# A change to a kernel

A Trainium2 kernel in Tile. Each change is traced through the code before it is run; then its result is given, and at the end why.

## The kernel

This version passes the check below. Parts that the changes do not touch are left out, as marked.

~~~python
from contextlib import ExitStack
import concourse.bass as bass
import concourse.tile as tile
from concourse import mybir
from concourse._compat import with_exitstack
from concourse.masks import make_identity
FP = mybir.dt.float32
BF = mybir.dt.bfloat16
I32 = mybir.dt.int32
U32 = mybir.dt.uint32
AF = mybir.ActivationFunctionType
ALU = mybir.AluOpType
# ... lines 13 to 17 left out
NT = H * W
# ... lines 19 to 21 left out
NCH = NT // N
# ... lines 23 to 28 left out
ET = DI // P
# ... lines 30 to 35 left out
ORDERED = {getattr(mybir.EngineType, e) for e in ("PE", "Activation", "DVE", "Pool", "SP")}
# ... lines 37 to 74 left out
def layer_norm(cx, pool, new_psum, src, dst, mul=None, rest=0, centred=False):
# ... lines 76 to 86 left out
    yield "PE"
# ... lines 88 to 97 left out
    for at in range(1 + rest):
# ... lines 99 to 103 left out
    for at in range(1 + rest):
# ... lines 105 to 132 left out
def conv_phase(cx, xT, w1, w3, w5, temp, qd, kd, vd, uk, uv):
# ... lines 134 to 137 left out
    with ExitStack() as ctx:
# ... lines 139 to 160 left out
        edges = {k: one.tile([P, 9, 6, TX], FP, name=f"edge{i}") for i, k in enumerate((0, 1, "q"))}
# ... lines 162 to 335 left out
        at = {"load": 0, "job": 0, "used": 0}
# ... lines 337 to 384 left out
        def transform_out(kind, pad, r0):
# ... lines 386 to 398 left out
            for n, fs in enumerate(f):
# ... lines 400 to 440 left out
        def norm_sums():
# ... lines 442 to 447 left out
            for j, (a, _, _, _) in enumerate(chunks):
# ... lines 449 to 452 left out
        def norm_inverse(chunks, ps):
# ... lines 454 to 459 left out
            for j, (_, kind, t, _) in enumerate(chunks):
# ... lines 461 to 493 left out
        with tc.manual_schedule(engines=ORDERED):
# ... lines 495 to 498 left out
            stats = one.tile([P, CT, NCH, 6], FP, name="stats")
            for t in range(CT):
                for c in range(NCH):
# ... lines 502 to 572 left out
            for n, (kind, half, t) in enumerate(units):
# ... lines 574 to 662 left out
class Group:
    def __init__(self, c, t, oT):
        self.c, self.t, self.oT = c, t, oT
        self.last = (c, t) == (NCH - 1, CT - 1)
def attention_phase(cx, early, xT, wproj, qd, kd, vd, x1d, ud):
    nc, tc = cx.nc, cx.tc
    with ExitStack() as ctx:
# ... lines 670 to 695 left out
        def project(c, oT):
# ... lines 697 to 711 left out
            if c == NCH - 1:
# ... lines 713 to 770 left out
        for c in range(NCH):
            q_t = q_next
            if c + 1 < NCH:
                q_next = load_q(c + 1)
            oT = op.tile([P, CT, N], FP, name="oT", tag="oT")
            for t in range(CT):
                g, sums = Group(c, t, oT), None
                for kb in range(NB):
# ... lines 779 to 806 left out
                    if (c, t, kb) == (NCH - 2, 1, 12):
# ... lines 808 to 812 left out
        for task in queue + [project(NCH - 1, oT)]:
            drain(task)
def general_attention_phase(cx, xT, wproj, over, qs, qd, kd, vd, md, x1d, ud):
# ... lines 816 to 822 left out
    with ExitStack() as ctx:
# ... lines 824 to 859 left out
        def maxima(p):
# ... lines 861 to 870 left out
            for b in range(NB):
                if b % 4 == 0 and b // 4 + 1 < NCH:
                    load_q(b // 4 + 1)
                part = sm.tile([P, 2, NCH], FP, name="part", tag="part")
                for kc in range(NCH):
# ... lines 876 to 882 left out
                    if kc == NCH - 1:
# ... lines 884 to 923 left out
        for p in range(4):
# ... lines 925 to 928 left out
            for c in range(NCH):
                if c + 1 < NCH:
# ... lines 931 to 964 left out
def mamba_phase(cx, early, w_in, w_x, w_out, w1, w2, x1d, ud, bcd, dtd, x2d, u2d, usum):
    nc, tc = cx.nc, cx.tc
    with ExitStack() as ctx:
        one = ctx.enter_context(tc.tile_pool(name="c_one", bufs=1))
        pr = ctx.enter_context(tc.tile_pool(name="c_pr", bufs=2))
        sp = ctx.enter_context(tc.tile_pool(name="c_sp", bufs=1))
        bcp = ctx.enter_context(tc.tile_pool(name="c_bc", bufs=5))
        dtp = ctx.enter_context(tc.tile_pool(name="c_dt", bufs=3))
        up = ctx.enter_context(tc.tile_pool(name="c_u", bufs=3))
        hp = ctx.enter_context(tc.tile_pool(name="c_h", bufs=4))
        ip = ctx.enter_context(tc.tile_pool(name="c_i", bufs=2))
        tl = ctx.enter_context(tc.tile_pool(name="c_tl", bufs=1))
        pda = ctx.enter_context(tc.tile_pool(name="c_pda", bufs=2, space=PSUM))
        py = ctx.enter_context(tc.tile_pool(name="c_py", bufs=1, space=PSUM))
        pmm = ctx.enter_context(tc.tile_pool(name="c_pmm", bufs=2, space=PSUM))
        ptl = ctx.enter_context(tc.tile_pool(name="c_ptl", bufs=1, space=PSUM))
        win, wx, wout, aneg, halo, state, taps = [], [], [], [], [], [], []
        halos = one.tile([P, 2, ET, 3], FP, name="halos")
        nc.gpsimd.memset(halos, 0.0)
        odd = one.tile([P, 2], FP, name="odd")
        nc.vector.tensor_reduce(odd, cx.ident.rearrange("p (a b) -> p b a", b=2), AX.X, ALU.add)
        nc.vector.tensor_scalar(odd[:, 1:2], odd[:, 1:2], 1e33, None, ALU.mult)
        nc.vector.memset(odd[:, 0:1], 0.0)
        for d in range(2):
            for lst, have, src, shape, nm in (
                (win, early.win, w_in, [P, CT, 2 * DI], "win"), (wx, early.wx, w_x, [P, ET, DR + 2 * DS], "wx"),
                (wout, None, w_out, [P, ET, C], "wout"),
            ):
                if d == 0 and have is not None:
                    lst.append(have)
                    continue
                t_ = one.tile(shape, FP, name=f"{nm}{d}")
                nc.sync.dma_start(out=t_, in_=src[d])
                lst.append(t_)
            aneg.append(one.tile([P, ET * DS], FP, name=f"aneg{d}"))
            halo.append(halos[:, d])
            st = one.tile([P, DI // 32, SQ], FP, name=f"state{d}")
            nc.vector.memset(st, 0.0)
            state.append(st)
            if d == 0:
                taps.append(early.taps)
                continue
            tp = one.tile([P, ET * 4, P], FP, name=f"taps{d}")
            diagonals(cx, tp, d)
            taps.append(tp)
        wdt = early.wdt
        w1s = one.tile([P, CT, 2 * C], FP, name="w1s")
        nc.sync.dma_start(out=w1s, in_=w1)
        w2s = one.tile([P, FT, C], FP, name="w2s")
        nc.sync.dma_start(out=w2s, in_=w2)
        skip = [one.tile([P, ET, P], FP, name=f"skip{d}") for d in range(2)]
        for d in range(2):
            for e in range(ET):
                nc.vector.tensor_scalar(
                    skip[d][:, e, :].rearrange("q (j p) -> q j p", j=4), cx.ident.rearrange("q (p j) -> q j p", j=4),
                    cx.col(f"dp{d}", e), None, ALU.mult,
                )
        b1c = one.tile([P, FT], FP, name="b1c")
        nc.vector.tensor_scalar(b1c, cx.col("b1", 0, FT), 0.01, None, ALU.mult)
        def mm_psum():
            return pmm.tile([P, N], FP, name="mm", tag="mm")
        def tl_psum():
            return ptl.tile([P, N], FP, name="tl", tag="tl")
        def in_proj(d, u, e):
            ps = mm_psum()
            for t in range(CT):
                nc.tensor.matmul(
                    ps, win[d][:, t, P * e : P * e + P], u[:, t, ::-1] if d else u[:, t, :],
                    start=t == 0, stop=t == CT - 1,
                )
            return ps
        def load_u(i):
            c, d = divmod(i, 2)
            u = early.new_u()
            nc.sync.dma_start(out=u, in_=ud[NCH - 1 - c if d else c])
            gots[i] = {"u": u}
        def in_pair(q, e):
            return [in_proj(q % 2, gots[q]["u"], e), in_proj(q % 2, gots[q]["u"], e + 1)]
        def few():
            return sp.tile([P, N], FP, name="few", tag="few", bufs=3)
        def prepare(q):
# ... lines 1046 to 1056 stand in the diff
            nc.scalar.copy(halo[d], xp[:, :, N : N + 3])
            for _ in range(4):
                yield
            xc = None
            for e in range(ET + 1):
                if e > 0:
                    xc = got["xc"] = xc or pr.tile([P, ET, N], FP, name="xc", tag="xc")
                    nc.scalar.activation(xc[:, e - 1, :], ps, AF.Identity, bias=cx.col(f"convb{d}", e - 1))
                if e < ET:
                    ps = mm_psum()
                    for k in range(4):
                        nc.tensor.matmul(
                            ps, taps[d][:, 4 * e + k, :], xp[:, e, k : k + N], start=k == 0, stop=k == 3
                        )
                yield
            nc.scalar.activation(xc, xc, AF.Silu)
            yield
            ps = mm_psum()
            nx = DR + 2 * DS
            for e in range(ET):
                nc.tensor.matmul(ps[0:nx, :], wx[d][:, e, :], xc[:, e, :], start=e == 0, stop=e == ET - 1)
            yield
            xd = few()[0:nx, :]
            nc.scalar.copy(xd, ps[0:nx, :])
            at = 0 if d else DR
            nc.sync.dma_start(out=bcd[q], in_=xd[at : at + 2 * DS, :])
            yield
            r = slice(32 * d, 32 * d + DR)
            ex = dt = None
            for e in range(ET + 1):
                if e > 0:
                    ex = early.wide("ex")[:, :, 0:N] if e == 1 else ex
                    dt = dt or sp.tile([P, ET, N], FP, name="dt", tag="dt")
                    nc.scalar.activation(ex[:, e - 1, :], ps, AF.Abs, bias=cx.col(f"dtb{d}", e - 1))
                    nc.scalar.activation(dt[:, e - 1, :], ps, AF.Relu, bias=cx.col(f"dtb{d}", e - 1))
                if e < ET:
                    ps = mm_psum()
                    nc.tensor.matmul(ps, wdt[r, P * e : P * e + P], xd[r, :], start=True, stop=True)
                yield
            nc.scalar.activation(ex, ex, AF.Exp, scale=-1.0)
            yield
            rds, sums = {}, {}
            for e in range(ET + 2):
                if e < ET:
                    rd = rds[e] = few()
                    nc.scalar.activation(rd, ex[:, e, :], AF.Identity, scale=-1.0, bias=-1.0)
                    nc.scalar.add(rd, rd, 1.0)
                if e > 1:
                    nc.scalar.copy(dt[:, e - 2, :], sums.pop(e - 2))
                if 0 < e <= ET:
                    ps = sums[e - 1] = mm_psum()
                    for v, x in enumerate((rds.pop(e - 1), ex[:, e - 1, :], dt[:, e - 1, :])):
# ... lines 1109 to 1129 stand in the diff
            if v == 0:
                eng.tensor_tensor(dt[:, e, :], dt[:, e, :], ex[:, e, :], ALU.add)
                if q < 2:
                    return
                if e == 0:
                    firsts[q] = ip.tile([P, ET], FP, name="first", tag="first", bufs=1)
                nc.gpsimd.tensor_tensor(firsts[q][:, e : e + 1], dt[:, e, 0:1], odd[:, 0:1], ALU.add)
                if e % 2:
                    first_rows[q, e // 2] = cx.rows.tile([P, 2], FP, name="first_row", tag="first_row", bufs=2)
                    nc.sync.dma_start(out=first_rows[q, e // 2], in_=firsts[q][:, e - 1 : e + 1])
            else:
                x = few()
                eng.tensor_tensor(x, dt[:, e, :], xc[:, e, :], ALU.mult)
                eng.tensor_tensor(dt[:, e, 0:1], dt[:, e, 0:1], odd[:, 1:2], ALU.add)
                for w, piece in enumerate((dt[:, e, :], x)):
                    nc.sync.dma_start(out=dtd[2 * q + w][e].rearrange("p j n -> (p j) n"), in_=piece)
        def load_first(q, h):
            t_ = got_first[q, h] = ip.tile([P, 4, 2], FP, name="first_r", tag="first_r", bufs=1)
            rows = first_rows.pop((q, h)).rearrange("(c j) e -> c (j e)", j=4)
            nc.sync.dma_start(out=t_.rearrange("p j e -> p (j e)"), in_=rows[:, None].to_broadcast([32, 4, 8]))
        def carry(q, h, part):
            tiles = slice(2 * h, 2 * h + 2)
            if part == 0:
                x = brought[q, h] = ip.tile([P, 2, 2, SQ], FP, name="brought", tag="in")
                first = got_first.pop((q, h)).rearrange("p (a b) e -> p e a b", b=2)[:, :, :, 1]
                a = aneg[q % 2].rearrange("p (e a b k) -> p e a b k", e=ET, a=2, b=2)[:, tiles, :, 1, :]
                nc.gpsimd.tensor_tensor(x, a, first[..., None].to_broadcast([P, 2, 2, SQ]), ALU.mult)
            elif part == 1:
                nc.scalar.activation(brought[q, h], brought[q, h], AF.Exp)
            else:
                old = state[q % 2].rearrange("p (e a b) k -> p e a b k", a=2, b=2)[:, tiles, :, 1, :]
                nc.gpsimd.tensor_tensor(brought[q, h], brought[q, h], old, ALU.mult)
        def load_bc(i, k):
            tiles = []
            for nm, r in (("b", 0), ("c", DS)):
                t_ = bcp.tile([P, N], FP, name=nm, tag=nm)
                rows = bcd[i][r : r + DS, :].rearrange("(s k) n -> k s n", s=4)[k]
                nc.sync.dma_start(out=t_, in_=rows[None].to_broadcast([32, 4, N]))
                tiles.append(t_)
            bcs[i, k] = tiles
        def load_dt(i, e, j):
            tiles = []
            for v, nm in enumerate(("dtr", "dtxr")):
                t_ = dtp.tile([P, 2, N], FP, name=nm, tag=nm)
                rows = dtd[2 * i + v][e, :, j : j + 2, :].rearrange("p j n -> p (j n)")
                nc.sync.dma_start(
                    out=t_.rearrange("p j n -> p (j n)"), in_=rows[:, None].to_broadcast([32, 4, 2 * N])
                )
                tiles.append(t_)
            dts[i, e, j] = tiles
        def output(i):
            c, d = divmod(i, 2)
            g = gots[i]["xc"]
            if d == 0:
                m_of[c] = tl.tile([P, CT, N], FP, name="m", tag="m", bufs=2)
            for co in range(CT):
                ps = mm_psum()
                for f in range(ET):
                    nc.tensor.matmul(
                        ps, wout[d][:, f, P * co : P * co + P], g[:, f, :], start=f == 0, stop=f == ET - 1
                    )
                yield
                if d == 0:
                    nc.scalar.copy(m_of[c][:, co, :], ps)
                else:
                    nc.vector.tensor_tensor(m_of[c][:, co, :], m_of[c][:, co, :], ps, ALU.add)
            yield
        def tail(c):
            m = m_of[c]
            hn = tl.tile([P, CT, N], FP, name="hn", tag="hn")
            yield from layer_norm(cx, tl, tl_psum, m, hn, nc.gpsimd, 2)
            x1 = tl.tile([P, CT, N], FP, name="x1", tag="ln_xc")
            nc.sync.dma_start(out=x1, in_=x1d[c])
            for t in range(CT):
                nc.scalar.activation(
                    hn[:, t, :], hn[:, t, :], AF.Identity, scale=cx.col("lng", t), bias=cx.col("lnb", t)
                )
            yield "DMA"
            yield "POOL"
            nc.gpsimd.tensor_tensor(m, x1, m, ALU.add)
            yield "PE"
# ... lines 1211 to 1213 left out
            for f in range(FT):
# ... lines 1215 to 1220 left out
                yield "PE"
                nc.vector.scalar_tensor_tensor(a, ps, cx.col("b1", f), a, ALU.add, ALU.max)
            x2 = m
            for co in range(CT):
# ... lines 1225 to 1230 left out
                yield "PE"
# ... lines 1232 to 1240 left out
        def start():
            got, xp = gots[0], early.xp
            x1 = tl.tile([P, CT, N], FP, name="x1", tag="a1b")
            nc.gpsimd.dma_start(out=x1, in_=x1d[NCH - 1])
# ... lines 1245 to 1298 left out
            zs = in_pair(0, ET)
# ... lines 1300 to 1305 left out
            for h in range(2):
                z = sp.tile([P, 2, N], FP, name="z", tag="z", bufs=3)
                got.setdefault("z", []).append(z)
                for f in range(2):
                    nc.scalar.copy(z[:, f, :], zs[f])
                if h == 0:
                    zs = in_pair(0, ET + 2)
# ... lines 1313 to 1316 left out
            nc.sync.dma_start(out=ud[NCH - 1], in_=un)
# ... lines 1318 to 1326 left out
            load_u(1)
# ... lines 1328 to 1330 left out
        def last_output():
            g, m = gots[2 * NCH - 1]["xc"], m_of[NCH - 1]
# ... lines 1333 to 1365 left out
                halves.append(a)
            for f in range(FT):
                for co in range(CT):
                    nc.tensor.matmul(
                        ps[co], w2s[:, f, P * co : P * co + P], halves[f // 2][:, f % 2, :], start=False, stop=f == FT - 1
                    )
            nc.scalar.activation(m[:, 0, :], ps[0], AF.Identity, bias=cx.col("b2", 0))
            nc.vector.tensor_scalar(m[:, 1, :], ps[1], cx.col("b2", 1), None, ALU.add)
            nc.sync.dma_start(out=x2d[c], in_=m)
            u2 = tl.tile([P, CT, N], FP, name="u2", tag="hn")
            fast_norm(cx, tl, tl_psum, m, u2)
            nc.sync.dma_start(out=u2d[c], in_=u2)
            nc.vector.tensor_reduce(usum[:, :, c : c + 1], u2, AX.X, ALU.add)
        halves = []
        slots = [
            (i, e, k, j) for i in range(2 * NCH) for e in range(ET) for k in range(SQ) for j in (0, 2)
        ]
        SPS = ET * SQ * 2
        firsts, first_rows, got_first, brought = {}, {}, {}, {}
        gots, bcs, dts, m_of, das, us, ys, hs = {}, {}, {}, {}, {}, {}, {}, {}
        def decay(n):
            if n >= len(slots):
                return
            i, e, k, j = slots[n]
            da = das[n] = pda.tile([P, 2, N], FP, name="da", tag="da")
            for v in range(2):
                a = SQ * (4 * e + j + v) + k
                nc.scalar.activation(
                    da[:, v, :], dts[i, e, j][0][:, v, :], AF.Exp, scale=aneg[i % 2][:, a : a + 1]
                )
        def inflow(n):
            if n >= len(slots):
                return
            i, e, k, j = slots[n]
            u = us[n] = up.tile([P, 2, N], FP, name="dbx", tag="dbx")
            nc.gpsimd.tensor_tensor(
                u, dts[i, e, j][1], bcs[i, k][0][:, None, :].to_broadcast([P, 2, N]), ALU.mult
            )
        def recur(n):
            i, e, k, j = slots[n]
            da, u = das[n], us.pop(n)
            h = hs[n] = hp.tile([P, 2, N], FP, name="h", tag="h")
            if n % SPS in POOLED:
                das[n] = h
            nc.vector.tensor_tensor_scan(
                das[n].rearrange("p v n -> p (v n)"), da.rearrange("p v n -> p (v n)"),
                u.rearrange("p v n -> p (v n)"), state[i % 2][:, 4 * e + j, k : k + 1], ALU.mult, ALU.add,
            )
            if n % SPS not in POOLED:
                nc.vector.tensor_tensor(h, da, bcs[i, k][1][:, None, :].to_broadcast([P, 2, N]), ALU.mult)
        def pooled(n):
            i, e, k, j = slots[n]
            nc.gpsimd.tensor_tensor(hs[n], hs[n], bcs[i, k][1][:, None, :].to_broadcast([P, 2, N]), ALU.mult)
        def bring(n):
            if n >= len(slots) or n in there:
                return
            there.add(n)
            i, e, k, j = slots[n]
            if i < 2:
                return
            nc.scalar.activation(
                us[n][:, 1, 0:1], us[n][:, 1, 0:1], AF.Identity, bias=brought[i, e // 2][:, e % 2, j // 2, k : k + 1]
            )
        def keep(n):
            i, e, k, j = slots[n]
            g = 4 * e + j
            nc.scalar.copy(state[i % 2][:, g : g + 2, k], das.pop(n)[:, :, N - 1])
        def sum_states(n):
            i, e, k, _ = slots[n]
            if k == 0:
                ys[i, e] = py.tile([P, N], FP, name="y", tag="y")
                nc.tensor.matmul(ys[i, e], skip[i % 2][:, e, :], gots[i]["xc"][:, e, :], start=True, stop=False)
            for j in range(4):
                nc.tensor.matmul(
                    ys[i, e][32 * j : 32 * j + 32, :], cx.sel, hs[n + j // 2][:, j % 2, :],
                    start=False, stop=k == SQ - 1,
                )
            del hs[n], hs[n + 1]
        def close(i, e):
            g, z = gots[i]["xc"], gots[i]["z"]
# ... lines 1446 to 1456 stand in the diff
            "DMA": {},
        }
        needs = ["PE"]
        with tc.manual_schedule(engines=ORDERED):
            gots[0] = {"u": early.u}
            begin = start()
            step(begin)
            coming = prepare(1)
            tails, prep, out, ending = [], None, None, None
            for n, (i, e, k, j) in enumerate(slots):
                at = n % SPS
                if at == 0:
                    prep, coming = coming, None
                if at in CARRY and 1 < i + (at > 16) < 2 * NCH:
                    carry(i + (at > 16), *CARRY[at])
                inflow(n + 2)
                if n > 0:
                    keep(n - 1)
                if n > 0:
                    decay(n + 1)
                bring(n + 1)
                if at == 8:
                    bring(n + 2)
                recur(n)
                nxt = (i, e + 1) if e < ET - 1 else (i + 1, 0)
                if nxt[0] < 2 * NCH:
                    if e == ET - 1 and j == 0:
                        load_bc(i + 1, k)
                    if (k, j) == (1, 2):
                        load_dt(*nxt, 0)
                    if (k, j) == (2, 2):
                        load_dt(*nxt, 2)
                if n > 0 and (n - 1) % SPS in POOLED:
                    pooled(n - 1)
                if j == 2 and n > 2 and (n - 3) % SPS in POOLED:
                    sum_states(n - 3)
                if j == 0 and n > 0:
                    if (n - 2) % SPS not in POOLED:
                        sum_states(n - 2)
                    if k == 0:
                        close(*slots[n - 2][:2])
                        if e == 0:
                            out = output(i - 1)
                if 1 <= at <= 3 and out is not None:
                    step(out)
                    if at == 3:
                        out = None
                        if (i - 1) % 2:
                            tails.append(tail((i - 1) // 2))
                if at == 0 and i > 0:
                    for z in gots[i]["z"]:
                        nc.scalar.activation(z, z, AF.Silu)
                if i == 0:
                    step(begin)
                step(prep, LATE.get(at, 1) if i == 0 else 1)
                if at >= SPS - AHEAD and i + 2 < 2 * NCH:
                    coming = coming or prepare(i + 2)
                    step(coming)
                if i > 0 and at in (2, 4):
                    dt_piece(i, 1, 2 if at == 2 else 3)
                if at == 1 and i > 1:
                    load_first(i, 1)
                elif at in (10, 30) and 1 < i + (at > 16) < 2 * NCH:
                    carry(i + (at > 16), at < 16, 1)
                if i == 2 * NCH - 1 and at in (26, 28):
                    ending = ending or last_output()
                    step(ending)
                if tails and (i == 2 * NCH - 1 or at not in FULL[needs[0]]):
                    needs[0] = next(tails[0], None)
                    if needs[0] is None:
                        tails.pop(0)
                        needs[0] = "PE"
            sum_states(len(slots) - 2)
            close(2 * NCH - 1, ET - 1)
            for t in tails:
                drain(t)
            drain(ending)
            last_tail(NCH - 1)
def expert_phase(cx, experts, x2d, u2d, usum, outT):
    nc, tc = cx.nc, cx.tc
    with ExitStack() as ctx:
# ... lines 1538 to 1600 left out
        for k in range(2):
            ew = one.tile([P, EXPERT_ROW], FP, name=f"ew{k}")
            for h, r in enumerate((rowf, rowg)):
# ... lines 1604 to 1636 left out
        def finish(c, r, x):
            o = io.tile([P, CT, N], FP, name="o", tag="o")
            new = lambda: pln.tile([P, N], FP, name="ln", tag="ln")
            if c < NCH - 1:
# ... lines 1641 to 1651 left out
        for c in range(NCH):
# ... lines 1653 to 1682 left out
):
# ... lines 1684 to 1688 left out
    usum = const.tile([P, CT, NCH], FP, name="usum")
# ... lines 1690 to 1695 left out
    x1d = scratch(NCH, [P, CT, N], "x1d")
    ud = scratch(NCH, [P, CT, N], "ud")
    bcd, dtd = scratch(2 * NCH, [2 * DS, N], "bcd"), scratch(4 * NCH, [ET, 32, 4, N], "dtd")
    x2d = scratch(NCH, [P, CT, N], "x2d")
    u2d = scratch(NCH, [P, CT, N], "u2d")
# ... lines 1701 to 1703 left out
    x1g, ug, x2g, u2g, bcg, dtg = (
        scratch(NCH, [P, CT, N], "x1g"), scratch(NCH, [P, CT, N], "ug"), scratch(NCH, [P, CT, N], "x2g"),
        scratch(NCH, [P, CT, N], "u2g"), scratch(2 * NCH, [2 * DS, N], "bcg"),
        scratch(4 * NCH, [ET, 32, 4, N], "dtg"),
# ... lines 1708 to 1806 left out
~~~

## The check

Each version is built for the chip and then run in the instruction-level simulator with its race detector on. The run must end, and the outputs must be finite and agree with the reference within bounds. A version can fail by a data race, a semaphore race, a deadlock, NaN or inf, wrong values, a read of memory that it has not written, or a refusal by the build. The simulator fills memory that was never written with NaN and refuses most reads of bytes that still belong to an earlier tile. Tile gives a tile its slot at its first write; tiles of one tag take their slots in the order in which the code first writes them, while other ready work may be reordered; a deadlock over slots is found when the kernel is built.

## Change 1, to the kernel above

~~~diff
--- before.py
+++ after.py
@@ -1046,11 +1046,13 @@
             d, got = q % 2, gots[q]
             ps = in_pair(q, 0)
             yield
+            yield
             xp = early.wide("xp")
             nc.scalar.copy(xp[:, :, 0:3], halo[d])
             for v in range(2):
                 nc.scalar.copy(xp[:, v, 3:], ps[v])
             ps = in_pair(q, 2)
+            yield
             yield
             for v in range(2):
                 nc.scalar.copy(xp[:, 2 + v, 3:], ps[v])
@@ -1109,21 +1111,22 @@
                         nc.tensor.matmul(ps, cx.ident, x, start=v == 0, stop=v == 2)
                 yield
             nc.scalar.activation(ex, ex, AF.Ln, bias=1.0)
+            zs = in_pair(q, ET)
             yield
             got["dt"] = dt
-            for at, (v, e) in enumerate(((0, 0), (1, 0), (0, 1), (1, 1), (0, 2), (0, 3))):
+            for at, (v, e) in enumerate(((0, 0), (1, 0), (0, 1), (0, 2), (0, 3), (1, 1))):
                 dt_piece(q, v, e, ex)
                 if at == 4 and q > 1:
                     load_first(q, 0)
-                if at in (1, 3):
-                    zs = in_pair(q, ET + at - 1)
-                if at in (2, 4):
+                if at == 1:
+                    zs = in_pair(q, ET + 2)
+                    if q + 1 < 2 * NCH:
+                        load_u(q + 1)
+                if at in (0, 2):
                     z = sp.tile([P, 2, N], FP, name="z", tag="z", bufs=3)
                     got.setdefault("z", []).append(z)
                     for f in range(2):
                         nc.scalar.copy(z[:, f, :], zs[f])
-                if at == 3 and q + 1 < 2 * NCH:
-                    load_u(q + 1)
                 yield
         def dt_piece(q, v, e, ex=None, eng=nc.gpsimd):
             dt, xc = gots[q]["dt"], gots[q]["xc"]
@@ -1446,11 +1449,11 @@
             nc.vector.tensor_tensor(g[:, e, :], ys.pop((i, e)), z[e // 2][:, e % 2, :], ALU.mult)
         there = set()
         CARRY = {30: (0, 0), 31: (0, 2), 9: (1, 0), 11: (1, 2)}
-        POOLED = {4, 10, 12, 18, 20, 28}
-        AHEAD = 3
-        LATE = {0: 0, 1: 0, 2: 0, 3: 0, 4: 0, 7: 5, 13: 2, 14: 2, 15: 2, 16: 2}
+        POOLED = {4, 10, 12, 18, 28}
+        AHEAD = 5
+        LATE = {0: 0, 1: 0, 2: 0, 3: 0, 4: 0, 6: 2, 7: 6, 13: 2, 14: 2, 15: 2, 16: 2}
         FULL = {
-            "PE": {0, 1, 2, 3, 4, 5, 6, 7, 9, 18, 19, 20, 21, 25, 27, 29, 30},
+            "PE": {0, 1, 2, 3, 4, 5, 6, 7, 9, 18, 19, 20, 21, 23, 25, 27, 29},
             "ACT": {0, 6, 7, 8, 16, 17, 18, 19, 20, 21, 22, 23, 30, 31},
             "POOL": {0, 1, 2, 4, 24, 25, 26, 27, 28, 29, 30, 31},
             "DVE": {8, 16},
~~~

### Trace

1. The diff in order.
 - `prepare`: one `yield` added after the first `in_pair` and one after the second. This touches tag `mm` (PSUM, 2 slots) and tile `xp`.
 - `zs = in_pair(q, ET)` moves into the segment of the `Ln` activation.
 - The piece order becomes (0,0),(1,0),(0,1),(0,2),(0,3),(1,1). The second `in_pair` and `load_u(q + 1)` go to index 1, and the z copies go to 0 and 2.
 - `POOLED` loses 20, `AHEAD` goes 3 to 5, and `LATE` gets `6: 2` and `7: 6`.
 - `FULL["PE"]` gains 23 and loses 30.

2. Sizes. `early.wx` feeds loops over `ET`, and pieces use e = 0..3 with z pairs at ET and ET+2, so ET is 4. `CARRY` and `FULL` reach 31, so SPS is 32 and SQ is 4.

3. Step count of `prepare`. The old yields are 1+1+4+5+1+1+1+5+1+6+1+6 = 33, so 34 steps. The budget was 3 steps ahead plus 32, or 35. The new count is 35 yields and 36 steps, against 5+32 = 37. The generator still runs to its end by `at` 30 of the following iteration.

4. Alignment for i > 0. Old segment s ran at `at` = s-4, and new segment s runs at s-6. The `Ln` segment was 27 (`at` 23) and is now 29 (`at` 23). Pieces were 28..33 and are now 30..35, both at `at` 24..29. The first convolution was segment 7 and is now 9, both at 3. Only the two opening segments move, to `at` 27 and 29.

5. Alignment for i = 0, through `LATE`. The old cumulative total at 24 is 1+1+5+5+8+8 = 28. The new one is 1+2+6+5+8+8 = 30. Both put piece 0 at `at` 24. At 6 the two steps are the empty segment and the `xp` segment, and at 7 six steps cover segments 4..9, ending with the first convolution as before. `start` issues `load_u(1)`, needed at `at` 5 as before, and its z code precedes that line.

6. Does `prepare(i+2)` find its `u` at `at` 27? `load_u(q + 1)` with q = i+1 is piece index 1, `at` 25, so `gots[i+2]` exists. Within one slot `step(prep, ...)` also precedes `step(coming)`. Slot side: the last reader of `u` of q is `in_pair(q, ET + 2)`, the line just before `load_u`. Whatever the slot count, the old tile has no later accessor. Closed.

7. Do the two `mm` slots hold? The sums loop ends at e = 5 with `nc.scalar.copy(dt[:, e - 2, :], sums.pop(e - 2))`, so both tiles have their last reader before `Ln`.
 - `zs` of ET takes both at 23 and is copied at 24.
 - The pair of ET+2 takes both at 25 and is copied at 26.
 - `coming` takes both at 27, copied at 29. Its second pair is written at 29 and copied at 31.
 - `output` takes one per step at 1 and 2, copied at 2 and 3, and `step(out)` precedes `step(prep)`, so the convolution at 3 comes afterwards.
 - Pieces at 27..29 use no PSUM. In the last iteration, where `last_output` runs at 26 and 28, no `prepare` is live.
 No tile has an accessor after the first write of its successor.

8. Tag z, 3 slots. The tiles of q come at `at` 24 and 26, earlier than the old 26 and 28. Tile m reuses the slot of m-3. The first z of i+1 takes the second of i-1, whose last reader is `close(i-1, 3)` at `at` 0. The second z of i+1 takes the first of i, whose last reader is `close(i, 1)` at `at` 16. In iteration 0, `close(0, 2)` at 24 needs the second z of `start`, already written. No slot wait points forward.

9. Could the earlier `xp` land on a live `ex`? `early.wide` is left out, so suppose they share one slot. The new `xp` is first written in segment 3, `at` 29. The last `ex` reader is piece (0,3), now index 4, `at` 28. The reordering keeps that read before the write: formerly 29 before 30, now 28 before 29. Piece (1,1) at 29 does not read `ex`. Closed even in that case.

10. Does piece (1,1), now at 29, still reach DRAM before its reload? `load_dt` for e = 1 runs at `at` 3 and 5 of the next iteration. For e = 0 it runs at 27 and 29, and the pieces for e = 0 are at 24 and 25. For (0,1) before (1,1): `firsts` reads `dt[:, 1, 0:1]` at index 2, and the `odd[:, 1:2]` addition of 1e33 comes at index 5. The carried value is read before the marker is added.

11. `load_first(q, 0)` at index 4 now follows (0,3), so `first_rows[q, 1]` is written before row 0 is read. Row 1 of q-1 is read by `load_first(i, 1)` at `at` 1 of that same iteration i = q-1, before row 1 of q is written. Tag `first_r` has one slot: (q,0) at 28 is consumed by `carry` at 30, and the previous (q-1,1) by `carry` at 9. `firsts` has one slot, and the old tile's last DMA read is in the previous iteration.

12. Tag `few`, 3 slots. The users are pieces at 25 and 29, then 2 and 4, then `xd` at 10. Each tile's accessors end within its own piece, and `xd` ends in the `dt` loop. `dt` has one slot; its last old access is `dt_piece(i, 1, 3)` at 4, before the new first write.

13. `POOLED` without 20. At n = 20 `das[n]` stays `da`, the scan writes PSUM, and VectorE multiplies it into `h`: one PSUM tensor and one SBUF tensor. The Trainium skill's PSUM page allows at most one PSUM tensor input on VectorE, which this meets. `sum_states(20)` runs at n = 22 by `(n - 2) % SPS not in POOLED`, once only, since the n = 23 test now fails. `keep(20)` at 21 precedes `decay(22)`, which reuses that slot. `h` of 20 and 21 are both written before 22.

14. `FULL["PE"]` still has 17 members, so a tail gets the same number of PE slots per iteration and only one offset changes. Tails run one after another. `m` has 2 slots and a tail has about three iterations before its slot is needed. The inside of `tail` and `last_output` is partly left out; in the last iteration every slot steps the tail.

15. Weighing. The arithmetic is unchanged and each moved instruction keeps its writer earlier and its slot's old readers earlier. The riskiest new access is the `xp` write at 29 over a possibly shared `ex`, closed by piece (0,3) moving to index 4. The second is the `u` read at 27, closed by `load_u` at index 1. The forecast is that this version passes; the small doubt lies in the omitted tail lines.

Verdict before the run: it passes the check (chance of passing: 90 in 100).

### Result

The version passed the check. It also gave the right result on a Trainium2 chip.

## Why change 1 passed

A near version produced NaN or inf:

~~~text
NonfiniteError: dtd2_120 has 131072 nan elements, 100%
~~~

From that version to this one:

~~~diff
--- before.py
+++ after.py
@@ -1452,5 +1452,5 @@
         POOLED = {4, 10, 12, 18, 28}
         AHEAD = 5
-        LATE = {0: 0, 1: 0, 2: 0, 3: 0, 4: 0, 7: 5, 13: 2, 14: 2, 15: 2, 16: 2}
+        LATE = {0: 0, 1: 0, 2: 0, 3: 0, 4: 0, 6: 2, 7: 6, 13: 2, 14: 2, 15: 2, 16: 2}
         FULL = {
             "PE": {0, 1, 2, 3, 4, 5, 6, 7, 9, 18, 19, 20, 21, 23, 25, 27, 29},
~~~

The place that decides is the first iteration. `load_dt(*nxt, 0)` runs when `(k, j) == (1, 2)`. For i = 0, e = 3 that is `at` 27, ahead of `step(prep, ...)` in the same slot. It reads `dtd[2]` at e = 0, which only piece (1,0) of `prepare(1)` writes.

The change puts two more yields ahead of the pieces, so (0,0) is step 30 and (1,0) step 31. `LATE` now gives 1+2+6+5+8+8 = 30 steps by `at` 24, so (1,0) runs at 25, two slots ahead of the load.

The near version kept `7: 5` and a default of 1 at 6, which gives 28 steps by 24. Piece (1,0) then falls at 27, after `load_dt(1, 0, 0)` in code order, so the load reads DRAM that nothing has yet written. The message names `dtd2`, which is `2 * q + w` with q = 1, w = 0. Its 131072 elements equal the broadcast read 32·4·2N if N is 512; N is not printed, so that match is likely.

Only i = 0 is exposed, as later iterations take one step per slot and start five slots early. The rule comes from the code: a DRAM load follows only writes issued earlier in code order.

The trace in hindsight. The forecast was right. Steps 5 and 10 decided it: `LATE` restores piece 0 to `at` 24, and the e = 0 pieces at 24 and 25 come before the loads at 27 and 29. Step 15 ranks the `xp` write first, yet the near run shows the order of piece (1,0) and `load_dt` in iteration 0 to be the fragile place.

Step 12 is false where it lists "The users are pieces at 25 and 29, then 2 and 4, then `xd` at 10": `rd = rds[e] = few()` makes four more per `prepare`, each read one step later, so the tag still holds. The other counts recompute.

Step 9 supposes a shared `wide` slot, and step 14 rests partly on left-out tail lines; the pass settles both for this version.

To carry over. When yields are added to a generator stepped by a slot table, recount the start-up iteration separately: each DRAM write must come before, in code order, the load placed at a fixed slot.
